# A change to a kernel

A Trainium2 kernel in raw Bass. Each change is traced through the code before it is run; then its result is given, and at the end why.

## The inputs

The reference program's inputs, by name, type and shape:

~~~text
L0_attn_x: float32 [4, 1024, 128]
L0_attn_phazor_init_re: float32 [128]
L0_attn_phazor_init_im: float32 [128]
L0_attn_phazor_angle: float32 [128]
L0_attn_ln_minus_ln_phazor_abs: float32 [128]
L0_attn_last_conv_re: float32 [128]
L0_attn_last_conv_im: float32 [128]
L0_attn_ln_phazor_scale: float32 [128]
L0_ffn_w_gate: float32 [352, 128]
L0_ffn_w_up: float32 [352, 128]
L0_ffn_w_down: float32 [128, 352]
~~~

## The kernel

This version passes the check below. Parts that the changes do not touch are left out, as marked.

~~~python
import math
import concourse.bass as bass
from concourse import mybir
from contextlib import ExitStack
def build(nc, x_in, params_in, w_in, out):
    F32, BF16, I32 = mybir.dt.float32, mybir.dt.bfloat16, mybir.dt.int32
    ALU = mybir.AluOpType
    ACT = mybir.ActivationFunctionType
    X_AXIS = mybir.AxisListType.X
    B, L, D = x_in.shape
    P = 128
    I = w_in.shape[1] - 6 * P
    NCH = 3
    ROWS = [min(P, I - P * c) for c in range(NCH)]
    CUT = [min(P * c, I - P) for c in range(NCH)]
    TWICE = P * (NCH - 1) - CUT[-1]
    BLK = 16
    TG = 4
    PAIR = 2
    GT = TG * P
    HALVES = L // GT
    NG = B * HALVES
    NT = B * L // P
    NP = NT // PAIR
    XB = D // BLK
    HB = I // BLK
    WB = w_in.shape[1] // BLK
    HBP = PAIR * HB
    XBG = TG * XB
    GU = 2 * NCH * P
    FIRST = 3
    TINY = 1e-12
    NUDGE = 1.0 + 2.0 ** -22
    K = 2.0 ** 22
    FLOOR = 1.5 * K
    BEND = 2.0 ** 23 / 12
    BASE = 2.0 ** 24 / 3
    ROUND = 1.5 * 2.0 ** 23
# ... lines 39 to 41 left out
    with ctx:
        def sb(name, shape, dt=F32):
            return ctx.enter_context(nc.sbuf_tensor(name, shape, dt))
        def ps(name, shape):
            return ctx.enter_context(nc.psum_tensor(name, shape, F32))
        def sem(name):
            return ctx.enter_context(nc.semaphore(name))
        x_all = sb("x_all", [P, NT, D])
        par = sb("par", [P, 7])
        w_raw = sb("w_raw", [P, WB * BLK])
        w_q = sb("w_q", [P, WB * BLK])
        w_big = sb("w_big", [P, GU], BF16)
        w_amax = sb("w_amax", [P, WB])
        w_scale = sb("w_scale", [P, WB])
        w_inv = sb("w_inv", [P, WB])
        wg_T = sb("wg_T", [P, I])
        wu_T = sb("wu_T", [P, I])
        wd_T = sb("wd_T", [P, NCH, D])
        ident = sb("ident", [P, P])
        consts = sb("consts", [P, 4])
        steps = sb("steps", [P, GT + 1], I32)
        turns = sb("turns", [P, GT + 1])
        whole = sb("whole", [P, GT + 1])
        fold = sb("fold", [P, GT + 1])
        diag = [sb(f"diag{k}", [P, P]) for k in range(3)]
        cos_t = sb("cos_t", [P, GT + 1])
        sin_t = sb("sin_t", [P, GT + 1])
        in_re = sb("in_re", [P, GT])
        in_im = sb("in_im", [P, GT])
# ... lines 71 to 103 left out
        hq = [sb(f"hq{k}", [P, PAIR, I]) for k in range(3)]
        hq_T = [sb(f"hq_T{k}", [P, NCH * P]) for k in range(3)]
        ps_u = ps("ps_u", [P, 2 * PAIR, 512])
        ps_g = ps("ps_g", [P, 512])
        ps_x = ps("ps_x", [P, 512])
        ps_h = ps("ps_h", [P, 512])
        ps_o = ps("ps_o", [P, 512])
        s_par = sem("par_loaded")
        s_w = sem("w_loaded")
        s_x = [sem(f"x_loaded{g}") for g in range(NG)]
        s_const = sem("const_columns")
        s_idz = sem("ident_zeroed")
        s_ident = sem("ident_ready")
        s_iota = sem("steps_ready")
        s_theta = sem("theta_step")
        s_dexp = sem("decay_rate_ready")
        s_vec = sem("vec_step")
        s_decay = sem("decay_and_gate_ready")
        s_dcol = sem("decay_columns_in_psum")
        s_turns = sem("turns_ready")
        s_whole = sem("whole_turns_step")
        s_frac = sem("part_turns_ready")
        s_fold = sem("folded_turns_ready")
        s_sin = sem("sine_ready")
        s_cos = sem("cosine_ready")
        s_diag = sem("diagonals_ready")
        s_tab = sem("in_table_in_psum")
        s_intab = sem("in_tables_ready")
        s_outtab = sem("out_tables_ready")
        s_init = sem("first_state_step")
        s_part = sem("turn_products")
        s_turned = sem("state_turned")
        s_wstep = sem("w_quant_step")
        s_wv = sem("w_over_scale")
        s_wabs = sem("w_abs_ready")
        s_winv = sem("w_inverses_ready")
        s_wq = sem("gate_up_quantised")
        s_dv = sem("w_down_over_scale")
        s_dsq = sem("w_down_squared")
        s_dbig = sem("w_down_big_ready")
        s_dt = sem("w_down_shifted")
        s_dr = sem("w_down_rounded")
        s_dq = sem("w_down_quantised")
        s_wT = sem("w_transposed")
        s_wTc = sem("w_T_copied")
        s_wcut = sem("w_overlap_cleared")
        s_bn = sem("moments_ready")
        s_ln = sem("ln_step")
        s_stats = sem("ln_ready")
# ... lines 153 to 189 left out
        (V_CR, V_CI, V_ANG, V_LND, V_LASTR, V_LASTI, V_SC) = range(7)
        def blocks(ap):
            return ap.rearrange("p (b e) -> p b e", e=BLK)
        def spread(ap):
            return ap.unsqueeze(2).to_broadcast([ap.shape[0], ap.shape[1], BLK])
        def flat(t):
            return t.rearrange("p j n -> p (j n)")
        def col(n):
            return vec[:, n:n + 1]
        def p(n):
            return par[:, n:n + 1]
        theta, decay, gate, neg_gate = col(2), col(10), col(11), col(12)
        first_re, first_im, neg_turn = col(18), col(19), col(20)
        base_c, quarter_c, round_c, unround_c = (consts[:, n:n + 1] for n in range(4))
        X_COLS = slice(HBP, HBP + XBG)
        def in_tiles(t):
            return t[:, :].rearrange("d (p j) -> d j p", j=TG)
        def slot(q):
            return ps_u[:, q % 2 * PAIR:(q % 2 + 1) * PAIR, :]
        def in_slot(q, j0=0, j1=PAIR):
            return slot(q)[:, j0:j1, 0:I]
        def slot_blocks(q, j0=0, j1=PAIR):
            return in_slot(q, j0, j1).rearrange("p j (b e) -> p j b e", e=BLK)
        def maxima(q):
            return slot(q)[:, 0, I:I + HBP + XBG]
        def sums(n, count):
            bank = (ps_h, ps_o)[n]
            return [bank[:, k * count:(k + 1) * count] for k in range(5)]
        def decay_row(q):
            return slot(q)[:, 0, 511:512].to_broadcast([P, GT])
        def pair_scales(t, j0=0, j1=PAIR):
            a = t[:, j0 * HB:j1 * HB].rearrange("p (j b) -> p j b", b=HB).unsqueeze(3)
            return a.to_broadcast([P, j1 - j0, HB, BLK])
        def x_scale(g):
            return den_x[g][:, :] if g < FIRST else den[2 * (g - 2) % 4][:, X_COLS]
        def x_inverse(g):
            return inv_x[g][:, :] if g < FIRST else inv[0][:, X_COLS]
        def with_x(q):
            return q % 2 == 0 and FIRST <= q // 2 + 2 < NG
        def hq_blocks(q, j0=0, j1=PAIR):
            return hq[q % 3][:, j0:j1, :].rearrange("p j (b e) -> p j b e", e=BLK)
        def hn_blocks(q, j0=0, j1=PAIR):
            return hn[q % 3][:, j0:j1, :].rearrange("p j (b e) -> p j b e", e=BLK)
        w_v = flat(ps_u[:, :, :])[:, 0:GU]
        LAST = NP - 1
        def parts(q):
            return ((0, PAIR),) if q < LAST else tuple((j, j + 1) for j in range(PAIR))
        def done(q, n=None):
            return q + 1 if q < LAST else LAST + 1 + (PAIR - 1 if n is None else n)
        def x_parts(g):
            return ((0, GT // 2), (GT // 2, GT)) if g == 0 else ((0, GT),)
        def x_done(g, n=1):
            return g + 1 + n
        @block.sync
        def _(sp):
            for g in range(NG):
                if g == HALVES:
                    sp.dma_start(w_raw[:, :], w_in[:, :]).then_inc(s_w, 16)
                sp.dma_start(x_all[:, g * TG:(g + 1) * TG, :], x_tiles[g]).then_inc(s_x[g], 16)
            for g in range(NG - 1):
                sp.wait_ge(s_oc, g + 1)
                sp.dma_start(out_tiles[g], x_all[:, g * TG:(g + 1) * TG, :]).then_inc(s_store, 16)
            for n, (j0, j1) in enumerate(((0, 2), (2, 3), (3, 4))):
                sp.wait_ge(s_oc, NG + n + 1)
                sp.dma_start(out_tiles[NG - 1][:, j0:j1, :],
                             x_all[:, (NG - 1) * TG + j0:(NG - 1) * TG + j1, :]).then_inc(s_store, 16)
            sp.wait_ge(s_store, 16 * (NG + 2))
        @block.gpsimd
        def _(pool):
            pool.iota(steps[:, :], pattern=[[1, GT + 1]], base=0, channel_multiplier=0).then_inc(s_iota, 1)
            pool.memset(ident[:, :], 0.0).then_inc(s_idz, 1)
            for c, value in ((base_c, BASE), (quarter_c, math.pi / 2), (round_c, ROUND), (unround_c, -ROUND)):
                pool.memset(c, value).then_inc(s_const, 1)
            pool.wait_ge(s_idz, 1)
            pool.affine_select(out=ident[:, :], in_=ident[:, :], compare_op=ALU.not_equal, fill=1.0,
                               base=0, pattern=[[-1, P]], channel_multiplier=1).then_inc(s_ident, 1)
            pool.wait_ge(s_theta, 2)
            pool.wait_ge(s_iota, 1)
            pool.tensor_scalar(turns[:, :], steps[:, :], theta, 0.0, ALU.mult, ALU.add).then_inc(s_turns, 1)
            n_v = [0]
            def v_step(ins):
                n_v[0] += 1
                ins.then_inc(s_vec, 1)
                pool.wait_ge(s_vec, n_v[0])
# ... lines 274 to 294 left out
            def part_turns():
                pool.wait_ge(s_whole, 2)
                pool.wait_ge(s_stats, 1)
                pool.tensor_tensor(turns[:, :], turns[:, :], whole[:, :], ALU.subtract).then_inc(s_frac, 1)
            def first_state():
                pool.wait_ge(s_sin, 1)
                pool.wait_ge(s_cos, 1)
                pool.tensor_tensor(col(14), p(V_LASTI), sin_t[:, 1:2], ALU.mult).then_inc(s_init, 1)
                pool.tensor_tensor(col(15), p(V_LASTI), cos_t[:, 1:2], ALU.mult).then_inc(s_init, 1)
                pool.tensor_tensor(col(16), p(V_LASTR), cos_t[:, 1:2], ALU.mult).then_inc(s_init, 1)
                pool.tensor_tensor(col(17), p(V_LASTR), sin_t[:, 1:2], ALU.mult).then_inc(s_init, 1)
                pool.wait_ge(s_init, 4)
                pool.tensor_tensor(first_re, col(16), col(14), ALU.subtract).then_inc(s_init, 1)
                pool.tensor_tensor(first_im, col(17), col(15), ALU.add).then_inc(s_init, 1)
                pool.tensor_scalar(neg_turn, sin_t[:, GT:GT + 1], -1.0, None, ALU.mult).then_inc(s_init, 1)
            def divide_x(g, n, c0, c1):
                if g < FIRST:
                    pool.wait_ge(s_xrc, 2 * g + 2)
                else:
                    pool.wait_ge(s_rc, 4 * g - 6)
                if g >= 3:
                    pool.wait_ge(s_xqT, x_done(g - 3))
                pool.tensor_tensor(blocks(xv[g % 3][:, c0:c1]), blocks(xn[g % 3][:, c0:c1]),
                                   spread(x_inverse(g)[:, c0 // BLK:c1 // BLK]), ALU.mult).then_inc(s_xv, 1)
            def shift_x(g, n, c0, c1):
                pool.wait_ge(s_xbig, x_done(g, n))
                pool.tensor_tensor(xt[g % 2][:, c0:c1], xbig[g % 2][:, c0:c1], xv[g % 3][:, c0:c1],
                                   ALU.subtract).then_inc(s_xt, 1)
            def shift_back_x(g, n, c0, c1):
                pool.wait_ge(s_xt, x_done(g, n))
                pool.tensor_tensor(xt[g % 2][:, c0:c1], xbig[g % 2][:, c0:c1], xt[g % 2][:, c0:c1],
                                   ALU.subtract).then_inc(s_xr, 1)
            def scale_x(g, n, c0, c1):
                pool.wait_ge(s_xr, x_done(g, n))
                pool.tensor_tensor(blocks(xv[g % 3][:, c0:c1]), blocks(xt[g % 2][:, c0:c1]),
                                   spread(x_scale(g)[:, c0 // BLK:c1 // BLK]), ALU.mult).then_inc(s_xq, 1)
            def divide_down():
                pool.wait_ge(s_winv, 1)
                pool.tensor_tensor(blocks(wd_v[:, :]), blocks(w_raw[:, GU:]), spread(w_inv[:, GU // BLK:]),
                                   ALU.mult).then_inc(s_dv, 1)
            def round_down():
                pool.wait_ge(s_dbig, 1)
                pool.tensor_tensor(wd_v[:, :], wd_big[:, :], wd_v[:, :], ALU.subtract).then_inc(s_dt, 1)
                pool.wait_ge(s_dt, 1)
                pool.tensor_tensor(wd_v[:, :], wd_big[:, :], wd_v[:, :], ALU.subtract).then_inc(s_dr, 1)
                pool.wait_ge(s_dr, 1)
                pool.tensor_tensor(blocks(w_q[:, GU:]), blocks(wd_v[:, :]), spread(w_scale[:, GU // BLK:]),
                                   ALU.mult).then_inc(s_dq, 1)
            def demodulate(g, table, u, ready, scanned, n_table):
                pool.wait_ge(s_xnTc, g + 1)
                if g == 0:
                    pool.wait_ge(s_intab, n_table)
                if g >= 2:
                    pool.wait_ge(scanned, g - 1)
                pool.tensor_tensor(u[g % 2][:, :], xn_T[g % 2][:, :], table[:, :],
                                   ALU.mult).then_inc(ready, 1)
            def demodulate_re(g):
                demodulate(g, in_re, u_re, s_ure, s_gre, 1)
            def demodulate_im(g):
                demodulate(g, in_im, u_im, s_uim, s_gim, 2)
            def modulate(g, table, state, scanned, y, ready, n_table):
                pool.wait_ge(scanned, g + 1)
                if g == 0:
                    pool.wait_ge(s_outtab, n_table)
                if g >= 3:
                    pool.wait_ge(s_down, TG * (g - 2))
                pool.tensor_tensor(y[g % 3][:, :], state[g % 2][:, :], table[:, :],
                                   ALU.mult).then_inc(ready, 1)
            def modulate_re(g):
                modulate(g, out_re, g_re, s_gre, y_re, s_yre, 1)
            def modulate_im(g):
                modulate(g, out_im, g_im, s_gim, y_im, s_yim, 2)
            def scale_h(q):
                pool.wait_ge(s_hn, done(q))
                if q >= 3:
                    pool.wait_ge(s_hT, PAIR * (q - 2))
                pool.tensor_tensor(hq_blocks(q), hn_blocks(q), pair_scales(den[q % 4]),
                                   ALU.mult).then_inc(s_hq, 1)
# ... lines 373 to 388 left out
            for q in range(NP):
                g = q // 2
                if q % 2 == 0:
                    if q == 2:
                        modulate_re(0)
                        modulate_im(0)
                        pool.wait_ge(s_wTc, 3)
                        pool.memset(wd_T[0:TWICE, NCH - 1, :], 0.0).then_inc(s_wcut, 1)
                    elif g > 0:
                        modulate_im(g - 1)
# ... lines 399 to 404 left out
                else:
# ... lines 406 to 412 left out
                    if g == 0:
                        divide_x(2, 1, 0, GT)
                        demodulate_re(1)
                        shift_x(2, 1, 0, GT)
                    if g + 2 < NG:
                        shift_back_x(g + 2, 1, 0, GT)
                        scale_x(g + 2, 1, 0, GT)
                    if 0 < g < NG - 1:
                        demodulate_re(g + 1)
            pool.wait_ge(s_hn, done(LAST, 0))
            pool.wait_ge(s_hT, PAIR * (LAST - 2))
            pool.tensor_tensor(hq_blocks(LAST, 0, 1), hn_blocks(LAST, 0, 1), pair_scales(den[LAST % 4], 0, 1),
                               ALU.mult).then_inc(s_hq, 1)
        @block.scalar
        def _(act):
            act.dma_start(par[:, :], params_in[:, :]).then_inc(s_par, 16)
            act.wait_ge(s_par, 16)
            act.activation(col(0), p(V_LND), ACT.Exp).then_inc(s_dexp, 1)
            act.activation(silu[0][:, 0, 0:1], p(V_LND), ACT.Silu)
            TURN = 2 * math.pi * (1 - 2.0 ** -22)
            def whole_turns():
                act.wait_ge(s_const, 4)
                act.wait_ge(s_turns, 1)
                act.activation(whole[:, :], turns[:, :], ACT.Identity, bias=round_c).then_inc(s_whole, 1)
                act.wait_ge(s_whole, 1)
                act.activation(whole[:, :], whole[:, :], ACT.Identity, bias=unround_c).then_inc(s_whole, 1)
            def sine_and_cosine():
                act.wait_ge(s_frac, 1)
                act.activation(sin_t[:, :], turns[:, :], ACT.Sin, scale=TURN).then_inc(s_sin, 1)
                act.activation(fold[:, :], turns[:, :], ACT.Abs).then_inc(s_fold, 1)
                act.wait_ge(s_fold, 1)
                act.activation(cos_t[:, :], fold[:, :], ACT.Sin, bias=quarter_c, scale=-TURN).then_inc(s_cos, 1)
            def diagonals():
                act.wait_ge(s_ident, 1)
                act.mul(diag[0][:, :], ident[:, :], p(V_CR)).then_inc(s_diag, 1)
                act.mul(diag[1][:, :], ident[:, :], p(V_CI)).then_inc(s_diag, 1)
                act.wait_ge(s_diag, 1)
                act.mul(diag[2][:, :], diag[0][:, :], -1.0).then_inc(s_diag, 1)
            def copy_in_table(n):
                act.wait_ge(s_tab, n + 1)
                act.copy((in_re, in_im)[n][:, :], ps_o[:, :]).then_inc(s_intab, 1)
            def out_tables():
                act.wait_ge(s_decay, 1)
                act.wait_ge(s_sin, 1)
                act.wait_ge(s_cos, 1)
                act.mul(out_re[:, :], cos_t[:, 0:GT], gate).then_inc(s_outtab, 1)
                act.mul(out_im[:, :], sin_t[:, 0:GT], neg_gate).then_inc(s_outtab, 1)
            def turn_state(g):
                b = g // HALVES
# ... lines 462 to 465 left out
                if b == 0:
                    act.wait_ge(s_init, 7)
                act.mul(turned[:, b, 2:3], im, neg_turn).then_inc(s_part, 1)
                act.mul(turned[:, b, 3:4], im, cos_c).then_inc(s_part, 1)
                act.wait_ge(s_part, 2 * b + 1)
                act.activation(turned[:, b, 0:1], re, ACT.Identity, scale=cos_c,
                               bias=turned[:, b, 2:3]).then_inc(s_turned, 1)
                act.wait_ge(s_part, 2 * b + 2)
                act.activation(turned[:, b, 1:2], re, ACT.Identity, scale=sin_c,
                               bias=turned[:, b, 3:4]).then_inc(s_turned, 1)
            def decay_columns():
                act.wait_ge(s_decay, 1)
                act.wait_ge(s_wq, 1)
                act.wait_ge(s_xrc, 4)
                for q in range(2):
                    act.copy(slot(q)[:, 0, 511:512], decay).then_inc(s_dcol, 1)
            def abs_w():
                act.wait_ge(s_wv, 1)
                act.activation(w_big[:, :], w_v, ACT.Abs, scale=K).then_inc(s_wabs, 1)
            def copy_weight(n):
                src, dst = ((ps_u[:, 3, :], wg_T[:, :]), (ps_h, wu_T[:, :]), (ps_o, flat(wd_T[:, :, :])))[n]
                act.wait_ge(s_wT, n + 1)
                act.copy(dst, src[:, 0:dst.shape[1]]).then_inc(s_wTc, 1)
            def big_down():
                act.wait_ge(s_dv, 1)
                act.activation(wd_sq[:, :], wd_v[:, :], ACT.Square, scale=math.sqrt(BEND)).then_inc(s_dsq, 1)
                act.wait_ge(s_dsq, 1)
                act.activation(wd_big[:, :], wd_sq[:, :], ACT.Identity, bias=base_c).then_inc(s_dbig, 1)
            def normalise(g, j0, j1):
                if g >= 3 and j0 == 0:
                    act.wait_ge(s_xv, x_done(g - 3))
                    act.wait_ge(s_xnT, g - 2)
                    act.wait_ge(s_xam, g - 2)
                for j in range(j0, j1):
                    t = g * TG + j
                    act.activation(xn[g % 3][:, j * D:(j + 1) * D], x_all[:, t, :], ACT.Identity,
                                   scale=rstd[:, t:t + 1], bias=shift[:, t:t + 1]).then_inc(s_xn, 1)
            def big_x(g, n, c0, c1):
                act.wait_ge(s_xv, x_done(g, n))
                if g >= 1:
                    act.wait_ge(s_xbig, x_done(g - 1))
                act.activation(xsq[:, c0:c1], xv[g % 3][:, c0:c1], ACT.Square,
                               scale=math.sqrt(BEND)).then_inc(s_xsq, 1)
                act.wait_ge(s_xsq, x_done(g, n))
                if g >= 2:
                    act.wait_ge(s_xr, x_done(g - 2))
                act.activation(xbig[g % 2][:, c0:c1], xsq[:, c0:c1], ACT.Identity, bias=base_c).then_inc(s_xbig, 1)
            def copy_xnT(g):
                act.wait_ge(s_xnT, g + 1)
                if g >= 2:
                    act.wait_ge(s_ure, g - 1)
                    act.wait_ge(s_uim, g - 1)
                act.copy(in_tiles(xn_T[g % 2]), ps_x[:, :].rearrange("d (j p) -> d j p", j=TG)).then_inc(s_xnTc, 1)
            def copy_xqT(g, n, c0, c1):
                act.wait_ge(s_xqT, x_done(g, n))
                if g >= 2:
                    act.wait_ge(s_up, TG * (g - 1))
                act.copy(xq_T[g % 2][:, c0:c1], ps_x[:, c0:c1]).then_inc(s_xqTc, 1)
            def silu_tile(t):
                q, j = t // PAIR, t % PAIR
                act.wait_ge(s_gate, t + 1)
                if q >= 2 and j == 0:
                    act.wait_ge(s_h, q - 1)
                act.activation(silu[q % 2][:, j, :], ps_g[:, 0:I], ACT.Silu).then_inc(s_silu, 1)
            def copy_hT(t):
                act.wait_ge(s_hT, t + 1)
                if t >= 3:
                    act.wait_ge(s_down, t - 2)
                act.copy(hq_T[t % 3][:, :], ps_h[:, 0:NCH * P]).then_inc(s_hTc, 1)
            def big_h(q, n, j0, j1):
                act.wait_ge(s_hv, done(q, n))
                act.activation(big[q % 2][:, j0:j1, :], in_slot(q, j0, j1), ACT.Abs, scale=K).then_inc(s_big, 1)
            def copy_out(g):
                act.wait_ge(s_down, TG * (g + 1))
                act.copy(flat(x_all[:, g * TG:(g + 1) * TG, :]), ps_o[:, :]).then_inc(s_oc, 1)
            whole_turns()
            diagonals()
            act.wait_ge(s_stats, 1)
            normalise(0, 0, TG)
            sine_and_cosine()
            normalise(1, 0, PAIR)
            abs_w()
            for n, (c0, c1) in enumerate(x_parts(0)):
                big_x(0, n, c0, c1)
            normalise(1, PAIR, TG)
            copy_in_table(0)
            copy_weight(0)
            copy_xqT(0, 0, 0, GT // 2)
            copy_weight(1)
            decay_columns()
            silu_tile(0)
            silu_tile(1)
            copy_xqT(0, 1, GT // 2, GT)
            big_x(1, 1, 0, GT)
            silu_tile(2)
            copy_in_table(1)
            silu_tile(3)
            copy_xnT(0)
            big_h(0, 0, 0, PAIR)
            big_down()
            copy_xqT(1, 1, 0, GT)
            out_tables()
            silu_tile(4)
            act.wait_ge(s_stats, 2)
            normalise(2, 0, TG)
            for q in range(1, NP):
                g = q // 2
# ... lines 573 to 614 left out
            for t, bank in ((NT - 4, ps_o), (NT - 3, slot(LAST - 1)[:, 0, :])):
                act.wait_ge(s_down, t + 1)
                act.copy(x_all[:, t, :], bank[:, 0:D]).then_inc(s_oc, 1)
            copy_hT(NT - 1)
            for t, bank in ((NT - 2, ps_x), (NT - 1, ps_g)):
                act.wait_ge(s_down, t + 1)
                act.copy(x_all[:, t, :], bank[:, 0:D]).then_inc(s_oc, 1)
        @block.tensor
        def _(pe):
            pe.wait_ge(s_ident, 1)
            def warm(bank, n):
                for _n in range(n):
                    pe.transpose(bank[:, 0:P], ident[:, :], ident[:, :])
            def turn_weight(n):
                if n < 2:
                    pe.wait_ge(s_wq, 1)
                else:
                    pe.wait_ge(s_dq, 1)
                    pe.wait_ge(s_stats, 2)
                for c in range(NCH):
                    if n < 2:
                        dst = (ps_u[:, 3, :], ps_h)[n]
                        w = w_q[0:ROWS[c], (n * NCH + c) * D:(n * NCH + c + 1) * D]
                        m = pe.transpose(dst[:, c * P:c * P + ROWS[c]], w, ident[0:ROWS[c], 0:ROWS[c]])
                    else:
                        w = w_q[:, 2 * NCH * D + CUT[c]:2 * NCH * D + CUT[c] + P]
                        m = pe.transpose(ps_o[:, c * P:(c + 1) * P], w, ident[:, :])
                m.then_inc(s_wT, 1)
            def turn_xn(g):
                pe.wait_ge(s_xn, TG * (g + 1))
                pe.wait_ge(s_xqTc, x_done(g))
                for j in range(TG):
                    m = pe.transpose(ps_x[:, j * P:(j + 1) * P], xn[g % 3][:, j * D:(j + 1) * D], ident[:, :])
                m.then_inc(s_xnT, 1)
            def turn_xq(g, n, c0, c1):
                pe.wait_ge(s_xq, x_done(g, n))
                if g > 0:
                    pe.wait_ge(s_xnTc, g)
                for c in range(c0, c1, P):
                    m = pe.transpose(ps_x[:, c:c + P], xv[g % 3][:, c:c + P], ident[:, :])
                m.then_inc(s_xqT, 1)
            def x_cols(t):
                return xq_T[t // TG % 2][:, t % TG * P:(t % TG + 1) * P]
            def gate_tile(t):
                if t == 0:
                    pe.wait_ge(s_wTc, 1)
                    pe.wait_ge(s_xqTc, 1)
                elif t == PAIR:
                    pe.wait_ge(s_xqTc, 2)
                elif t % TG == 0:
                    pe.wait_ge(s_xqTc, x_done(t // TG))
                if t > 0:
                    pe.wait_ge(s_silu, t)
                pe.matmul(ps_g[:, 0:I], x_cols(t), wg_T[:, :], start=True, stop=True).then_inc(s_gate, 1)
            def up_tile(t):
                q, j = t // PAIR, t % PAIR
                if t == 0:
                    pe.wait_ge(s_wTc, 2)
                    pe.wait_ge(s_dcol, 2)
                if q >= 2 and j == 0:
                    pe.wait_ge(s_hn, done(q - 2))
                pe.matmul(slot(q)[:, j, 0:I], x_cols(t), wu_T[:, :], start=True, stop=True).then_inc(s_up, 1)
            def up_pair(q):
                for j in range(PAIR):
                    up_tile(q * PAIR + j)
            def in_table(n):
                (d0, d1) = ((diag[0], diag[1]), (diag[1], diag[2]))[n]
                if n == 0:
                    pe.wait_ge(s_diag, 3)
                    pe.wait_ge(s_sin, 1)
                    pe.wait_ge(s_cos, 1)
                else:
                    pe.wait_ge(s_intab, 1)
                pe.matmul(ps_o[:, :], d0[:, :], cos_t[:, 0:GT], start=True, stop=False)
                pe.matmul(ps_o[:, :], d1[:, :], sin_t[:, 0:GT], start=False, stop=True).then_inc(s_tab, 1)
            def turn_h(t):
                q, j = t // PAIR, t % PAIR
                if t == NT - 1:
                    pe.wait_ge(s_hqe, 1)
                elif j == 0:
                    pe.wait_ge(s_hq, q + 1)
                if t > 0:
                    pe.wait_ge(s_hTc, t)
                for c in range(NCH):
                    m = pe.transpose(ps_h[:, c * P:(c + 1) * P], hq[q % 3][:, j, CUT[c]:CUT[c] + P], ident[:, :])
                m.then_inc(s_hT, 1)
            def sum_parts(t, o):
                g, j = t // TG, t % TG
                if j == 0:
                    pe.wait_ge(s_yre, g + 1)
                    pe.wait_ge(s_yim, g + 1)
                    if t > 0:
                        pe.wait_ge(s_oc, g)
                pe.matmul(o, ident[:, :], x_all[:, t, :], start=True, stop=False)
                pe.matmul(o, in_tiles(y_re[g % 3])[:, j, :], ident[:, :], start=False, stop=False,
                          is_transpose=True)
                pe.matmul(o, in_tiles(y_im[g % 3])[:, j, :], ident[:, :], start=False, stop=False,
                          is_transpose=True)
            def sum_down(t, o):
                pe.wait_ge(s_hTc, t + 1)
                if t == 0:
                    pe.wait_ge(s_wcut, 1)
                for c in range(NCH):
                    m = pe.matmul(o, hq_T[t % 3][:, c * P:(c + 1) * P], wd_T[:, c, :],
                                  start=False, stop=(c == NCH - 1))
                m.then_inc(s_down, 1)
            def out_cols(t):
                return ps_o[:, t % TG * P:(t % TG + 1) * P]
            warm(ps_o, 16)
            in_table(0)
            turn_weight(0)
            turn_xq(0, 0, 0, GT // 2)
            turn_weight(1)
            gate_tile(0)
            up_tile(0)
            gate_tile(1)
            turn_xq(0, 1, GT // 2, GT)
            up_tile(1)
            gate_tile(2)
            in_table(1)
            turn_xn(0)
            for q in range(NP):
                a, b = 2 * q - 4, 2 * q - 3
                if q < LAST:
                    gate_tile(2 * q + 3)
                if q >= 2:
                    turn_h(b)
                if q >= 4 and q % 2 == 0 and q // 2 + 1 < NG:
                    turn_xq(q // 2 + 1, 1, 0, GT)
                if q < LAST:
# ... lines 745 to 767 left out
            sum_down(a, out_cols(a))
            pe.wait_ge(s_xnTc, NG)
            pe.wait_ge(s_silu, NT)
            for n in range(PAIR):
# ... lines 772 to 778 left out
        def _(dve):
            dve.wait_ge(s_par, 16)
            dve.tensor_tensor(col(1), p(V_ANG), p(V_SC), ALU.mult).then_inc(s_theta, 1)
            dve.wait_ge(s_theta, 1)
            dve.tensor_scalar(theta, col(1), 1.0 / (2 * math.pi), None, ALU.mult).then_inc(s_theta, 1)
            n_ln = [0]
            def ln_step(ins):
                n_ln[0] += 1
                ins.then_inc(s_ln, 1)
                dve.wait_ge(s_ln, n_ln[0])
            def moments(g0, g1):
                for g in range(g0, g1):
                    dve.wait_ge(s_x[g], 16)
                    for t in range(g * TG, (g + 1) * TG):
                        m = dve.bn_stats(bn[:, t, :], x_all[:, t, :])
                m.then_inc(s_bn, 1)
            def statistics(g0, g1, n):
                ts = slice(g0 * TG, g1 * TG)
                means, rests, gaps, var, part = sums(min(g0, 1), (g1 - g0) * TG)
                dve.wait_ge(s_bn, n)
                if g0 > 0:
                    dve.wait_ge(s_intab, 2)
                n0 = n_ln[0]
                dve.tensor_reduce(means, bn[:, ts, 1:5:3], X_AXIS, ALU.add).then_inc(s_ln, 1)
                dve.tensor_reduce(rests, bn[:, ts, 2:6:3], X_AXIS, ALU.add).then_inc(s_ln, 1)
                dve.wait_ge(s_ln, n0 + 1)
                for dst in (gaps, apart[:, ts]):
                    dve.scalar_tensor_tensor(dst, means, 0.5, bn[:, ts, 1], ALU.mult, ALU.subtract).then_inc(s_ln, 1)
                dve.wait_ge(s_ln, n0 + 2)
                dve.tensor_scalar(within[:, ts], rests, 1.0 / D, 1e-5, ALU.mult, ALU.add).then_inc(s_ln, 1)
                n_ln[0] += 5
                dve.wait_ge(s_ln, n0 + 5)
                ln_step(dve.tensor_tensor(gaps, gaps, apart[:, ts], ALU.mult))
                ln_step(dve.tensor_tensor(var, gaps, within[:, ts], ALU.add))
                ln_step(dve.tensor_scalar(rstd[:, ts].bitcast(I32), var.bitcast(I32), -0.5, float(0x5f3759df),
                                          ALU.mult, ALU.add))
                for _n in range(3):
                    ln_step(dve.tensor_tensor(part, var, rstd[:, ts], ALU.mult))
                    ln_step(dve.scalar_tensor_tensor(part, part, -0.5, rstd[:, ts], ALU.mult, ALU.mult))
                    ln_step(dve.scalar_tensor_tensor(rstd[:, ts], part, 1.5, rstd[:, ts], ALU.add, ALU.mult))
                dve.scalar_tensor_tensor(shift[:, ts], means, -0.5, rstd[:, ts], ALU.mult,
                                         ALU.mult).then_inc(s_stats, 1)
            def scale_of_w():
                dve.wait_ge(s_w, 16)
                dve.tensor_reduce(w_amax[:, :], blocks(w_raw[:, :]), X_AXIS, ALU.max,
                                  apply_absolute_value=True).then_inc(s_wstep, 1)
                dve.wait_ge(s_wstep, 1)
                dve.tensor_scalar(w_inv[:, :], w_amax[:, :], NUDGE / 6, TINY, ALU.mult, ALU.max).then_inc(s_wstep, 1)
                dve.tensor_scalar(w_scale[:, :], w_amax[:, :], 1.0 / 6 / NUDGE, TINY / NUDGE, ALU.mult,
                                  ALU.max).then_inc(s_wstep, 1)
                dve.wait_ge(s_wstep, 2)
                dve.reciprocal(w_inv[:, :], w_inv[:, :]).then_inc(s_winv, 1)
            def divide_w():
                dve.wait_ge(s_winv, 1)
                dve.tensor_tensor(blocks(w_v), blocks(w_raw[:, 0:GU]), spread(w_inv[:, 0:GU // BLK]),
                                  ALU.mult).then_inc(s_wv, 1)
            def round_w():
                dve.wait_ge(s_wabs, 1)
                dve.scalar_tensor_tensor(w_v, w_big[:, :], FLOOR, w_v, ALU.max, ALU.subtract).then_inc(s_wstep, 1)
                dve.wait_ge(s_wstep, 4)
                dve.scalar_tensor_tensor(w_v, w_big[:, :], FLOOR, w_v, ALU.max, ALU.subtract).then_inc(s_wstep, 1)
                dve.wait_ge(s_wstep, 5)
                dve.tensor_tensor(blocks(w_q[:, 0:GU]), blocks(w_v), spread(w_scale[:, 0:GU // BLK]),
                                  ALU.mult).then_inc(s_wq, 1)
            def x_amax(g, dst):
                dve.wait_ge(s_xn, TG * (g + 1))
                dve.tensor_reduce(dst, blocks(xn[g % 3][:, :]), X_AXIS, ALU.max,
                                  apply_absolute_value=True).then_inc(s_xam, 1)
            def scale_of_first_x(g):
                x_amax(g, maxima(1)[:, X_COLS])
                dve.wait_ge(s_xam, g + 1)
                dve.tensor_scalar(den_x[g][:, :], maxima(1)[:, X_COLS], NUDGE / 6, TINY * NUDGE, ALU.mult,
                                  ALU.max).then_inc(s_xrc, 1)
                dve.wait_ge(s_xrc, 2 * g + 1)
                dve.reciprocal(inv_x[g][:, :], den_x[g][:, :]).then_inc(s_xrc, 1)
            def product(q):
                dve.wait_ge(s_silu, PAIR * (q + 1))
                dve.wait_ge(s_up, PAIR * (q + 1))
                dve.tensor_tensor(in_slot(q), silu[q % 2][:, :, :], in_slot(q), ALU.mult).then_inc(s_h, 1)
            def amax_h(q):
                dve.wait_ge(s_h, q + 1)
                dve.tensor_reduce(maxima(q)[:, 0:HBP].rearrange("p (j b) -> p j b", b=HB), slot_blocks(q),
                                  X_AXIS, ALU.max, apply_absolute_value=True).then_inc(s_ham, 1)
            def scales(q, x):
                n = HBP + (XBG if x else 0)
                dve.wait_ge(s_ham, q + 1)
                if x:
                    g = q // 2 + 2
                    dve.wait_ge(s_xam, g + 1)
                    dve.wait_ge(s_xv, x_done(g - 1))
                    dve.wait_ge(s_xq, x_done(g - 2))
                dve.tensor_scalar(den[q % 4][:, 0:n], maxima(q)[:, 0:n], NUDGE / 6, TINY * NUDGE, ALU.mult,
                                  ALU.max).then_inc(s_rc, 1)
                dve.wait_ge(s_rc, 2 * q + 1)
                dve.reciprocal(inv[q % 2][:, 0:n], den[q % 4][:, 0:n]).then_inc(s_rc, 1)
            def divide_h(q):
                dve.wait_ge(s_rc, 2 * q + 2)
                for j0, j1 in parts(q):
                    dve.tensor_tensor(slot_blocks(q, j0, j1), slot_blocks(q, j0, j1),
                                      pair_scales(inv[q % 2], j0, j1), ALU.mult).then_inc(s_hv, 1)
            def shift_h(q, n, j0, j1):
                dve.wait_ge(s_big, done(q, n))
                dve.scalar_tensor_tensor(in_slot(q, j0, j1), big[q % 2][:, j0:j1, :], FLOOR, in_slot(q, j0, j1),
                                         ALU.max, ALU.subtract).then_inc(s_ht, 1)
            def shift_back_h(q, n, j0, j1):
                dve.wait_ge(s_ht, done(q, n))
                if q >= 3:
                    dve.wait_ge(s_hq, q - 2)
                dve.scalar_tensor_tensor(hn[q % 3][:, j0:j1, :], big[q % 2][:, j0:j1, :], FLOOR, in_slot(q, j0, j1),
                                         ALU.max, ALU.subtract).then_inc(s_hn, 1)
            def scan(g, q, n, state, u, ready, scanned, made, first):
                dve.wait_ge(ready, g + 1)
                if q < LAST:
                    dve.wait_ge(s_up, PAIR * (q + 1) + 1)
                if g >= 2:
                    dve.wait_ge(made, g - 1)
                if g == 0:
                    dve.wait_ge(s_init, 6)
                if g % HALVES:
                    dve.wait_ge(s_turned, g + 1)
                init = turned[:, g // HALVES, n:n + 1] if g % HALVES else first
                dve.tensor_tensor_scan(state[g % 2][:, :], decay_row(q + 1), u[g % 2][:, :], init,
                                       ALU.mult, ALU.add).then_inc(scanned, 1)
            moments(0, 2)
            statistics(0, 2, 1)
            scale_of_w()
            scale_of_first_x(0)
            divide_w()
            moments(2, 3)
            round_w()
            scale_of_first_x(1)
            moments(3, NG)
            for q in range(NP):
                g = q // 2
                if q > 0:
                    shift_h(q - 1, 0, 0, PAIR)
                    shift_back_h(q - 1, 0, 0, PAIR)
                product(q)
                amax_h(q)
                if q == 1:
                    scale_of_first_x(2)
                if with_x(q):
                    x_amax(g + 2, maxima(q)[:, X_COLS])
                scales(q, with_x(q))
                divide_h(q)
                if q == 0:
                    statistics(2, NG, 3)
                if q == 1 or q % 2 == 0 and q > 0:
                    scan(g, q, 0, g_re, u_re, s_ure, s_gre, s_yre, first_re)
                if q % 2 == 1 and q < LAST or q == LAST - 1:
                    scan(g, q, 1, g_im, u_im, s_uim, s_gim, s_yim, first_im)
            for n, (j0, j1) in enumerate(parts(LAST)):
                shift_h(LAST, n, j0, j1)
            for n, (j0, j1) in enumerate(parts(LAST)):
                shift_back_h(LAST, n, j0, j1)
            dve.wait_ge(s_hn, done(LAST))
# ... lines 935 to 937 left out
def kernel(L0_attn_x, L0_attn_phazor_init_re, L0_attn_phazor_init_im, L0_attn_phazor_angle,
# ... lines 939 to 947 left out
        L0_attn_ln_phazor_scale)], axis=1))
    def chunks(w):
        rows, d = w.shape
        n = -(-rows // 128)
        padded = np.zeros((n * 128, d), w.dtype)
        padded[:rows] = w
        return padded.reshape(n, 128, d).transpose(1, 0, 2).reshape(128, n * d)
# ... lines 955 to 959 left out
    aps = [nc.dram_tensor(name, a.shape, F32, kind="ExternalInput").ap() for name, a in ins.items()]
    o = nc.dram_tensor("out", x.shape, F32, kind="ExternalOutput").ap()
# ... lines 962 to 965 left out
~~~

## The check

Each version is built for the chip and then run in the instruction-level simulator with its race detector on. The run must end, and the outputs must be finite and agree with the reference within bounds. A version can fail by a data race, a semaphore race, a deadlock, NaN or inf, wrong values, a read of memory that it has not written, or a refusal by the build. The simulator fills memory that was never written with NaN and refuses most reads of bytes that still belong to an earlier tile.

## Change 1, to the kernel above

~~~diff
--- before.py
+++ after.py
@@ -50,6 +50,8 @@
         par = sb("par", [P, 7])
         w_raw = sb("w_raw", [P, WB * BLK])
         w_q = sb("w_q", [P, WB * BLK])
+        w_v = sb("w_v", [P, GU])
+        w_sq = sb("w_sq", [P, GU], BF16)
         w_big = sb("w_big", [P, GU], BF16)
         w_amax = sb("w_amax", [P, WB])
         w_scale = sb("w_scale", [P, WB])
@@ -58,6 +60,8 @@
         wu_T = sb("wu_T", [P, I])
         wd_T = sb("wd_T", [P, NCH, D])
         ident = sb("ident", [P, P])
+        plus = sb("plus", [P, P], BF16)
+        minus = sb("minus", [P, P], BF16)
         consts = sb("consts", [P, 4])
         steps = sb("steps", [P, GT + 1], I32)
         turns = sb("turns", [P, GT + 1])
@@ -114,6 +118,7 @@
         s_const = sem("const_columns")
         s_idz = sem("ident_zeroed")
         s_ident = sem("ident_ready")
+        s_signs = sem("signed_idents_ready")
         s_iota = sem("steps_ready")
         s_theta = sem("theta_step")
         s_dexp = sem("decay_rate_ready")
@@ -135,7 +140,9 @@
         s_turned = sem("state_turned")
         s_wstep = sem("w_quant_step")
         s_wv = sem("w_over_scale")
-        s_wabs = sem("w_abs_ready")
+        s_wsq = sem("w_squared")
+        s_wbig = sem("w_big_ready")
+        s_wr = sem("w_rounded")
         s_winv = sem("w_inverses_ready")
         s_wq = sem("gate_up_quantised")
         s_dv = sem("w_down_over_scale")
@@ -213,7 +220,7 @@
         def maxima(q):
             return slot(q)[:, 0, I:I + HBP + XBG]
         def sums(n, count):
-            bank = (ps_h, ps_o)[n]
+            bank = (ps_o, ps_h)[n]
             return [bank[:, k * count:(k + 1) * count] for k in range(5)]
         def decay_row(q):
             return slot(q)[:, 0, 511:512].to_broadcast([P, GT])
@@ -230,7 +237,10 @@
             return hq[q % 3][:, j0:j1, :].rearrange("p j (b e) -> p j b e", e=BLK)
         def hn_blocks(q, j0=0, j1=PAIR):
             return hn[q % 3][:, j0:j1, :].rearrange("p j (b e) -> p j b e", e=BLK)
-        w_v = flat(ps_u[:, :, :])[:, 0:GU]
+        def w_bank(n):
+            return ps_u[:, n, 0:NCH * D]
+        def w_cols(n):
+            return slice(n * NCH * D, (n + 1) * NCH * D)
         LAST = NP - 1
         def parts(q):
             return ((0, PAIR),) if q < LAST else tuple((j, j + 1) for j in range(PAIR))
@@ -426,6 +436,9 @@
         @block.scalar
         def _(act):
             act.dma_start(par[:, :], params_in[:, :]).then_inc(s_par, 16)
+            act.wait_ge(s_ident, 1)
+            act.mul(plus[:, :], ident[:, :], 1.0).then_inc(s_signs, 1)
+            act.mul(minus[:, :], ident[:, :], -1.0).then_inc(s_signs, 1)
             act.wait_ge(s_par, 16)
             act.activation(col(0), p(V_LND), ACT.Exp).then_inc(s_dexp, 1)
             act.activation(silu[0][:, 0, 0:1], p(V_LND), ACT.Silu)
@@ -436,10 +449,11 @@
                 act.activation(whole[:, :], turns[:, :], ACT.Identity, bias=round_c).then_inc(s_whole, 1)
                 act.wait_ge(s_whole, 1)
                 act.activation(whole[:, :], whole[:, :], ACT.Identity, bias=unround_c).then_inc(s_whole, 1)
-            def sine_and_cosine():
+            def sine():
                 act.wait_ge(s_frac, 1)
                 act.activation(sin_t[:, :], turns[:, :], ACT.Sin, scale=TURN).then_inc(s_sin, 1)
                 act.activation(fold[:, :], turns[:, :], ACT.Abs).then_inc(s_fold, 1)
+            def cosine():
                 act.wait_ge(s_fold, 1)
                 act.activation(cos_t[:, :], fold[:, :], ACT.Sin, bias=quarter_c, scale=-TURN).then_inc(s_cos, 1)
             def diagonals():
@@ -475,13 +489,16 @@
                                bias=turned[:, b, 3:4]).then_inc(s_turned, 1)
             def decay_columns():
                 act.wait_ge(s_decay, 1)
-                act.wait_ge(s_wq, 1)
+                act.wait_ge(s_wq, 2)
                 act.wait_ge(s_xrc, 4)
                 for q in range(2):
                     act.copy(slot(q)[:, 0, 511:512], decay).then_inc(s_dcol, 1)
-            def abs_w():
+            def square_w():
                 act.wait_ge(s_wv, 1)
-                act.activation(w_big[:, :], w_v, ACT.Abs, scale=K).then_inc(s_wabs, 1)
+                act.activation(w_sq[:, :], w_v[:, :], ACT.Square, scale=math.sqrt(BEND)).then_inc(s_wsq, 1)
+            def big_w():
+                act.wait_ge(s_wsq, 1)
+                act.activation(w_big[:, :], w_sq[:, :], ACT.Identity, bias=base_c).then_inc(s_wbig, 1)
             def copy_weight(n):
                 src, dst = ((ps_u[:, 3, :], wg_T[:, :]), (ps_h, wu_T[:, :]), (ps_o, flat(wd_T[:, :, :])))[n]
                 act.wait_ge(s_wT, n + 1)
@@ -542,22 +559,24 @@
             diagonals()
             act.wait_ge(s_stats, 1)
             normalise(0, 0, TG)
-            sine_and_cosine()
-            normalise(1, 0, PAIR)
-            abs_w()
-            for n, (c0, c1) in enumerate(x_parts(0)):
-                big_x(0, n, c0, c1)
-            normalise(1, PAIR, TG)
-            copy_in_table(0)
+            normalise(1, 0, TG)
+            (n0, (a0, a1)), (n1, (b0, b1)) = enumerate(x_parts(0))
+            square_w()
+            big_x(0, n0, a0, a1)
+            big_w()
+            big_x(0, n1, b0, b1)
+            sine()
             copy_weight(0)
             copy_xqT(0, 0, 0, GT // 2)
             copy_weight(1)
             decay_columns()
             silu_tile(0)
+            cosine()
             silu_tile(1)
             copy_xqT(0, 1, GT // 2, GT)
             big_x(1, 1, 0, GT)
             silu_tile(2)
+            copy_in_table(0)
             copy_in_table(1)
             silu_tile(3)
             copy_xnT(0)
@@ -625,9 +644,18 @@
             def warm(bank, n):
                 for _n in range(n):
                     pe.transpose(bank[:, 0:P], ident[:, :], ident[:, :])
+            def round_w():
+                pe.wait_ge(s_wv, 1)
+                for n in range(2):
+                    pe.matmul(w_bank(n), ident[:, :], w_v[:, w_cols(n)], start=True, stop=False)
+                pe.wait_ge(s_signs, 2)
+                pe.wait_ge(s_wbig, 1)
+                for n in range(2):
+                    pe.matmul(w_bank(n), plus[:, :], w_big[:, w_cols(n)], start=False, stop=False)
+                    pe.matmul(w_bank(n), minus[:, :], w_big[:, w_cols(n)], start=False, stop=True).then_inc(s_wr, 1)
             def turn_weight(n):
                 if n < 2:
-                    pe.wait_ge(s_wq, 1)
+                    pe.wait_ge(s_wq, n + 1)
                 else:
                     pe.wait_ge(s_dq, 1)
                     pe.wait_ge(s_stats, 2)
@@ -721,7 +749,9 @@
             def out_cols(t):
                 return ps_o[:, t % TG * P:(t % TG + 1) * P]
             warm(ps_o, 16)
-            in_table(0)
+            pe.wait_ge(s_stats, 1)
+            warm(ps_o, 24)
+            round_w()
             turn_weight(0)
             turn_xq(0, 0, 0, GT // 2)
             turn_weight(1)
@@ -731,6 +761,7 @@
             turn_xq(0, 1, GT // 2, GT)
             up_tile(1)
             gate_tile(2)
+            in_table(0)
             in_table(1)
             turn_xn(0)
             for q in range(NP):
@@ -796,8 +827,7 @@
                 ts = slice(g0 * TG, g1 * TG)
                 means, rests, gaps, var, part = sums(min(g0, 1), (g1 - g0) * TG)
                 dve.wait_ge(s_bn, n)
-                if g0 > 0:
-                    dve.wait_ge(s_intab, 2)
+                dve.wait_ge(s_ident if g0 == 0 else s_wTc, 1 if g0 == 0 else 2)
                 n0 = n_ln[0]
                 dve.tensor_reduce(means, bn[:, ts, 1:5:3], X_AXIS, ALU.add).then_inc(s_ln, 1)
                 dve.tensor_reduce(rests, bn[:, ts, 2:6:3], X_AXIS, ALU.add).then_inc(s_ln, 1)
@@ -830,16 +860,14 @@
                 dve.reciprocal(w_inv[:, :], w_inv[:, :]).then_inc(s_winv, 1)
             def divide_w():
                 dve.wait_ge(s_winv, 1)
-                dve.tensor_tensor(blocks(w_v), blocks(w_raw[:, 0:GU]), spread(w_inv[:, 0:GU // BLK]),
+                dve.tensor_tensor(blocks(w_v[:, :]), blocks(w_raw[:, 0:GU]), spread(w_inv[:, 0:GU // BLK]),
                                   ALU.mult).then_inc(s_wv, 1)
-            def round_w():
-                dve.wait_ge(s_wabs, 1)
-                dve.scalar_tensor_tensor(w_v, w_big[:, :], FLOOR, w_v, ALU.max, ALU.subtract).then_inc(s_wstep, 1)
-                dve.wait_ge(s_wstep, 4)
-                dve.scalar_tensor_tensor(w_v, w_big[:, :], FLOOR, w_v, ALU.max, ALU.subtract).then_inc(s_wstep, 1)
-                dve.wait_ge(s_wstep, 5)
-                dve.tensor_tensor(blocks(w_q[:, 0:GU]), blocks(w_v), spread(w_scale[:, 0:GU // BLK]),
-                                  ALU.mult).then_inc(s_wq, 1)
+            def scale_w():
+                for n in range(2):
+                    dve.wait_ge(s_wr, n + 1)
+                    dve.tensor_tensor(blocks(w_q[:, w_cols(n)]), blocks(w_bank(n)),
+                                      spread(w_scale[:, n * NCH * XB:(n + 1) * NCH * XB]),
+                                      ALU.mult).then_inc(s_wq, 1)
             def x_amax(g, dst):
                 dve.wait_ge(s_xn, TG * (g + 1))
                 dve.tensor_reduce(dst, blocks(xn[g % 3][:, :]), X_AXIS, ALU.max,
@@ -904,10 +932,11 @@
             scale_of_w()
             scale_of_first_x(0)
             divide_w()
-            moments(2, 3)
-            round_w()
             scale_of_first_x(1)
-            moments(3, NG)
+            moments(2, 5)
+            scale_w()
+            moments(5, NG)
+            statistics(2, NG, 3)
             for q in range(NP):
                 g = q // 2
                 if q > 0:
@@ -921,8 +950,6 @@
                     x_amax(g + 2, maxima(q)[:, X_COLS])
                 scales(q, with_x(q))
                 divide_h(q)
-                if q == 0:
-                    statistics(2, NG, 3)
                 if q == 1 or q % 2 == 0 and q > 0:
                     scan(g, q, 0, g_re, u_re, s_ure, s_gre, s_yre, first_re)
                 if q % 2 == 1 and q < LAST or q == LAST - 1:
~~~

### Trace

1. The hunks in order.
   - New SBUF `w_v` [P, GU] fp32, `w_sq` bf16, `plus` and `minus` bf16. `w_v` stops being a PSUM view.
   - New `s_signs`, `s_wsq`, `s_wbig`, `s_wr`; `s_wabs` goes.
   - `sums` swaps banks: n=0 is now `ps_o`, n=1 is now `ps_h`.
   - `w_bank(n)` is bank n of `ps_u`, columns 0:384; `w_cols(n)` is 384 columns.
   - ACT: `plus`/`minus` are made first; sine and cosine are split; `decay_columns` waits `s_wq` 2; `square_w` and `big_w` replace `abs_w`; `cosine` and `copy_in_table(0)` move later.
   - PE: `round_w` is added, `turn_weight` waits `s_wq` n+1, `warm(ps_o, 24)` follows a wait on `s_stats`, and `in_table(0)` moves after `gate_tile(2)`.
   - DVE: the `statistics` wait changes, `scale_w` replaces `round_w`, moments are regrouped to (0,2), (2,5), (5,NG), and `statistics(2, NG, 3)` moves ahead of the loop.

2. New SBUF names. `w_v` takes 3072 bytes per partition, `w_sq` 1536, `plus` and `minus` 256 each, 5 KiB in all. The total cannot be formed because other allocations are left out. Writers: `divide_w` writes `w_v` before `s_wv`; `square_w` waits `s_wv` 1, `big_w` waits `s_wsq` 1, PE waits `s_wv`, `s_signs` 2 and `s_wbig`. Every first read of these buffers follows a write.

3. `round_w` on PE. For banks 0 and 1: the fp32 matmul of `ident` and `w_v` with start=True, then +big, then −big. Each group has its own bank, so neither start clears the other's bits. Each output is 384 fp32 columns, below 512. Does bf16 `w_big` pick the right step? BEND·4 + BASE is 2^23 and BEND·16 + BASE is 2^24, so fp32 spacing is 0.5 below |w|=2, 1 from 2 to 4, and 2 above. A bf16 error near 2^23 moves the bend by roughly 0.01 in w; near 2 and 4 both steps round to the same point. At w=6 the value is about 30.8 million, below 2^25. The arithmetic holds.

4. `scale_w` reads `w_bank(n)` after `s_wr` n+1, increments by the last matmul of that bank. One PSUM input and one SBUF input are legal on VectorE. While DVE reads bank 0, PE may write bank 1, a different bank. `w_scale` is the third `s_wstep` increment and the old waits for 4 and 5 are gone. However, the reciprocal that raises `s_winv` is issued after `w_scale`, and `divide_w` waits for `s_winv`; the Trainium skill gives VectorE a strict FIFO queue, so that write is finished by then.

5. `ps_u` neighbours. `scale_of_first_x` uses `maxima(1)`, bank 2 from column I. `round_w` uses banks 0 and 1. `turn_weight(0)` uses bank 3. `decay_columns` writes column 511 of banks 0 and 2 after `s_wq` 2 and `s_xrc` 4, so both the reads of banks 0 and 1 and the bank 2 maxima are past. `up_tile(0)` waits `s_dcol` 2. These are ordered.

6. `ps_h` as scratch for `statistics(2, NG, 3)`. DVE waits `s_wTc` 2, raised by `copy_weight(1)`, the last reader of `ps_h` before. The next PE writer, `turn_h(0)`, waits `s_hq` 1, which comes through `scale_h` and the DVE loop behind the statistics. Does the earlier position deadlock? `s_wTc` 2 needs `s_wq` 2 (already issued by `scale_w`), `turn_xq(0, 0, ...)` and ACT's copies; none of the printed ones needs a later DVE instruction. `s_bn` still reaches 3 through three calls if NG exceeds 5.

7. `ps_o` as scratch for `statistics(0, 2, 1)`. With g1−g0 = 2 and TG = 4, count is 8, so the five views are columns 0:40 of `ps_o`. DVE writes `means` and `rests` there after `dve.wait_ge(s_bn, n)` and `s_ident` ≥ 1. PE, from its start, does `pe.wait_ge(s_ident, 1)` and then `warm(ps_o, 16)`, whose sixteen transposes write `bank[:, 0:P]`, columns 0:128 of the same bank on all 128 partitions. Is there an order between the two?

8. The edges. `warm` carries no `then_inc`. The next PE wait, `pe.wait_ge(s_stats, 1)`, orders the second `warm(ps_o, 24)` after the statistics, not the first sixteen before them. `s_ident` is raised by GpSimd and is the condition that *releases* the warm transposes as well as DVE; it says nothing about their completion. `s_bn` comes from `bn_stats`, which depends only on `s_x` DMAs. No PE increment precedes the statistics on any path: the first PE increment is `s_wr` in `round_w`, which is after `s_stats`. So the sixteen transposes and the DVE accesses to columns 0:40 are unordered. Before the change `sums(0)` was `ps_h`, which PE did not touch that early.

9. Could timing serve instead? The x load may well take longer than the transposes, but that is no order: a late `ident` from GpSimd, or an early x load, puts them together. The consequence would be overwritten `means`, and on the chip a bank collision in one bank and quadrant, which the Trainium skill describes as a `PSUM_COLLISION` error for TensorE writing against VectorE reading or writing.

10. A removed wait: the second statistics formerly waited `s_intab` 2, and `turn_weight(2)` on `ps_o` waits `s_stats` 2. That chain no longer says that `copy_in_table(1)` has read `ps_o`. The call of `turn_weight(2)` is in a left-out part. If it stands after a wait for `s_xnTc` 1, ACT order (`copy_in_table(1)` before `copy_xnT(0)`) covers it; otherwise this is a second race. It stays open.

11. `in_table(0)` moved: its first matmul writes `ps_o` after PE has passed `s_stats` 1, so the scratch of step 7 is dead by then. `copy_in_table(0)` sits after `silu_tile(2)` on ACT, and PE reaches `in_table(0)` after `gate_tile(2)`, so ACT has what it needs; `in_table(1)` then waits `s_intab` 1. The cosine now follows `silu_tile(0)`; where GpSimd calls `first_state` is left out, so a cycle through it cannot be judged.

12. Weighing. The certain fault on the printed lines is step 8: PE's first warm-up writes and DVE's statistics share `ps_o` columns 0:40 with no ordering edge, near the start of the run. The `s_intab` matter comes later and depends on unseen lines. The forecast is a data race reported on `ps_o`.

Verdict before the run: it fails with a data race (chance of passing: 8 in 100).

### Result

The version failed with a data race.

~~~text
PsumBankConflict: PSUM bank conflict (core 0): DVE WRITE(ps_o) and the earlier PE WRITE(ps_o) both use PSUM bank 7, partitions 0-31, and nothing orders them: the earlier instruction is PE instruction #16 and engine DVE is only synchronized with PE instructions through #0.
Prior Instruction I-848 :  PE Matmult out=[dt.float32@ps_o_set:[[512, 128], [1, 128]]] in=[dt.float32@ident_set:[[128, 128], [1, 128]], dt.float32@ident_set:[[128, 128], [1, 128]]] start_tensor_calc=True stop_tensor_calc=True is_transpose=True tile_size=(128, 128) tile_position=(0, 0) 
Current Instruction I-1534 : DVE TensorReduce wait:S[ident_ready]>=1 out=[dt.float32@ps_o_set:[[512, 128], [1, 8]]] in=[dt.float32@bn_set+1:[[192, 128], [6, 8], [3, 2]]] op=AluOpType.add axis=AxisListType.X  update:S[ln_step]++1
~~~

## Trying a fix

Step 8 found it: PE instruction #16 (I-848) is the last of `warm(ps_o, 16)`, I-1534 is DVE's `means` reduction, both in bank 7, with DVE synchronized only through #0. The warm-up output is scratch; `ps_x` separates the banks, having no other early user printed.

~~~diff
--- before.py
+++ after.py
@@ -749,5 +749,5 @@
             def out_cols(t):
                 return ps_o[:, t % TG * P:(t % TG + 1) * P]
-            warm(ps_o, 16)
+            warm(ps_x, 16)
             pe.wait_ge(s_stats, 1)
             warm(ps_o, 24)
~~~

The statistics keep `ps_o` alone until `s_stats` 1 releases the second warm-up. The next printed `ps_x` writer is PE itself, and ACT reads it only after `s_xqT`. Step 10 closes too: `s_dq` needs `big_down`, which follows `copy_in_table(1)` on ACT. No space or count changes. The main risk is a deadlock through the unseen GpSimd call of `first_state`, because `cosine` now comes later; that is less likely than a pass. Chance of passing: 78 in 100.

The patched version passed the check.

The pass confirms that moving the first warm-up to `ps_x` ends the reported conflict; the patched version was not run on a chip. It cures the fault: both sides may still overlap, in different banks, and nothing of the change is given up. The first statistics' wait on `s_ident` now orders nothing printed, since DVE reads no `ident` there; dropping it was not tested. The position of `first_state` was a guess at left-out lines, and the pass shows no deadlock from it.

## Why change 1 failed

The rule comes from the message and the Trainium skill alike: two engines that use one PSUM bank and quadrant need an order between them. Before the change the first scratch lay in `ps_h`, which PE first writes in `turn_weight(1)`, after DVE's statistics.

On a chip, overlap raises `PSUM_COLLISION` and mostly drops the VectorE write, per the skill; nothing printed excludes it. A chip run: not run.

The trace in hindsight. Steps 7 and 8 decided it. Step 10 is false where it says that without a wait for `s_xnTc` 1 there is a second race: `turn_weight(2)` waits for `s_dq` 1, which `round_down` raises only after `s_dbig` 1, and ACT runs `big_down` after `copy_in_table(1)`. The patched version keeps that arrangement, and the checker reported nothing there. The pass likewise shows no deadlock from the moved cosine (step 11) or the earlier statistics (step 6).

To carry over. When scratch moves to another PSUM bank, list every access that another engine makes to that bank, warm-up transposes without an increment included, and ask which wait orders each one before or after the new use; where it must come before, an increment has to show its completion. A semaphore that releases both engines orders neither against the other.
